# A change to a kernel

A Trainium2 kernel in raw Bass. Each change is traced through the code before it is run; then its result is given, and at the end why.

## The inputs

From the reference program:

~~~python
kernel_name = 'mk_dlrm_tower_d1_rec_r8_ea4f64'
~~~

The reference program's inputs, by name, type and shape:

~~~text
dense_ctx: float32 [1024, 16]
ids: int32 [1024, 32]
tbl_0: float32 [1000, 16]
tbl_1: float32 [12500, 16]
tbl_2: float32 [125000, 16]
tbl_3: float32 [12500, 16]
tbl_4: float32 [125000, 16]
tbl_5: float32 [1250, 16]
tbl_6: float32 [1000, 16]
tbl_7: float32 [1000, 16]
tbl_8: float32 [1250, 16]
tbl_9: float32 [125000, 16]
tbl_10: float32 [1000, 16]
tbl_11: float32 [12500, 16]
tbl_12: float32 [125000, 16]
tbl_13: float32 [125000, 16]
tbl_14: float32 [1000, 16]
tbl_15: float32 [1250, 16]
tbl_16: float32 [125000, 16]
tbl_17: float32 [12500, 16]
tbl_18: float32 [125000, 16]
tbl_19: float32 [12500, 16]
tbl_20: float32 [1000, 16]
tbl_21: float32 [12500, 16]
tbl_22: float32 [125000, 16]
tbl_23: float32 [125000, 16]
tbl_24: float32 [125000, 16]
tbl_25: float32 [1000, 16]
tbl_26: float32 [125000, 16]
tbl_27: float32 [1000, 16]
tbl_28: float32 [1250, 16]
tbl_29: float32 [1000, 16]
tbl_30: float32 [125000, 16]
tbl_31: float32 [12500, 16]
W_top1: float32 [208, 512]
b_top1: float32 [512]
W_top2: float32 [512, 256]
b_top2: float32 [256]
W_top3: float32 [256, 1]
L0_rec_W0: float32 [32, 32, 64]
L0_rec_W1: float32 [32, 64, 64]
L0_rec_W2: float32 [32, 64, 64]
~~~

## The kernel

This version passes the check below. Lines that stand in the diff are not repeated here, as marked.

~~~python
from contextlib import ExitStack
import concourse.bass as bass
from concourse import mybir
F32 = mybir.dt.float32
I32 = mybir.dt.int32
U32 = mybir.dt.uint32
ALU = mybir.AluOpType
RELU = mybir.ActivationFunctionType.Relu
AX_X = mybir.AxisListType.X
B, M, D = 1024, 32, 16
K = 64
# ... lines 12 to 21 stand in the diff
RING = 4
M_BUFS = 3
EDGE = 128
L0_UNITS = 2
PER_ITER = 2 * DVE_UNITS + L0_UNITS
F1, F2 = 512, 256
NCTX = 16
def build(nc, ids, limits, tables, wa, wb, w1, w2, wt1, bt1, wt2, bt2, wt3, dense, out):
    ctx = ExitStack()
    with ctx:
        def sb(name, shape, dt=F32):
            return ctx.enter_context(nc.sbuf_tensor(name, shape, dt))
        def pb(name, shape):
            return ctx.enter_context(nc.psum_tensor(name, shape, F32))
        def sem(name):
            return ctx.enter_context(nc.semaphore(name))
        x0_dram = nc.dram_tensor("x0_scratch", [NP, 2 * M, PAIR], F32).ap()
        ids_sb = sb("ids_sb", [128, NP * GPP], I32)
        lim_sb = sb("lim_sb", [128, 2])
        rows_sb = sb("rows_sb", [128, NP * GPP], U32)
        row_now = [sb(f"row_now{i}", [128, GPP], U32) for i in range(2)]
        gath = [sb(f"gath{i}", [128, GPP, D]) for i in range(2)]
        x_rep = sb("x_rep", [128, PAIR])
        x_rot = sb("x_rot", [128, 4, PAIR])
        x16 = sb("x16", [2 * M, 2, CHUNK])
        m_rep = sb("m_rep", [128, M_BUFS * T, PAIR])
        wa_sb = sb("wa_sb", [128, 5, K])
        wb_sb = sb("wb_sb", [128, 4, K])
        w0_sb = sb("w0_sb", [128, 4, K])
        w_sb = [None, sb("w1_sb", [128, 2, T, K]), sb("w2_sb", [128, 2, T, K])]
        b1_sb = sb("b1_sb", [128, F1 // 128])
        b2_sb = sb("b2_sb", [128, F2 // 128])
        wt3_sb = sb("wt3_sb", [128, F2 // 128])
        state = [sb(f"state{l}", [128, CHUNK]) for l in range(3)]
        z_sb = [sb(f"z{l}_sb", [128, NP, BC]) for l in range(3)]
        xb_pool = [sb(f"xb_pool{l}", [128, PAIR]) for l in range(2)]
        prod = sb("prod", [128, RING, 2, PAIR])
        prod16 = sb("prod16", [2 * M, CHUNK])
        prod_pool = sb("prod_pool", [128, POOL_UNITS, 2, PAIR])
        z01 = x_rot[:, 0, :]
        z2c = x_rot[0:K + NCTX, 1, :]
        wt2_sb = x_rot[:, 2, :].rearrange("p (c f) -> p c f", f=F2)
        wt1a = x_rot[:, 3, 0:F1]
        wt1b = x_rot[0:K + NCTX, 3, F1:2 * F1]
        h1 = prod[:, 0:2, :, :].rearrange("p a b c -> p (a b) c")
        h2 = prod[:, 2, :, :]
        y_sb = prod[0:1, 3, 0, :]
        rep = [pb(f"rep{v}", [128, PAIR]) for v in range(2)]
        acc = [[pb("acc0", [128, CHUNK])] * 2, [pb(f"acc1_{i}", [128, CHUNK]) for i in range(2)],
               [pb("acc2", [128, CHUNK])] * 2]
        top = [rep[0][:, 0:CHUNK], rep[0][:, CHUNK:PAIR], rep[1][:, 0:CHUNK], rep[1][:, CHUNK:PAIR]]
        ids_in = sem("ids_in")
        w0_in = sem("w0_in")
        w1_in = sem("w1_in")
        w2_in = sem("w2_in")
        top_in = sem("top_in")
        rows_ready = sem("rows_ready")
        w0_summed = sem("w0_summed")
        w0_ready = sem("w0_ready")
        rows_staged = sem("rows_staged")
# ... lines 82 to 87 stand in the diff
        unit_ready = sem("unit_ready")
        unit_used = sem("unit_used")
        p16_ready = sem("p16_ready")
        p16_used = sem("p16_used")
        pool_ready = sem("pool_ready")
        pool_used = sem("pool_used")
        edge_ready = sem("edge_ready")
        rep_ready = sem("rep_ready")
        state_ready = [sem(f"state_ready{l}") for l in range(3)]
        z_ready = [sem(f"z_ready{l}") for l in range(3)]
        xb_ready = [sem(f"xb_ready{l}") for l in range(2)]
        sp_passed = sem("sp_passed")
        pool_passed = sem("pool_passed")
        z_in = [sem(f"z_in{i}") for i in range(2)]
        top_ready = sem("top_ready")
        top_read = sem("top_read")
        h2_ready = sem("h2_ready")
        y_done = sem("y_done")
        y_ready = sem("y_ready")
        out_done = sem("out_done")
        def after(eng, s, count):
            if isinstance(count, int) and count <= 0:
                return
            eng.wait_ge(s, count)
        def apart(eng, mark, s, count):
            eng.wait_ge(s, count)
            if not isinstance(count, int):
                eng.sem_inc(mark, 1)
        def units_before(p):
            if isinstance(p, int) and p == 0:
                return L0_UNITS
            return PER_ITER * p + L0_UNITS - DVE_UNITS - (L0_UNITS if isinstance(p, int) and p == NP else 0)
        def layer2_at(p):
            if isinstance(p, int) and p == NP:
                return 0
            return L0_AT if isinstance(p, int) and p == NP - 1 else L2_AT
        def slot_of(p, par, n):
            if isinstance(p, int):
                return (units_before(p) + n) % RING
            return (PER_ITER * par + L0_UNITS - DVE_UNITS + n) % RING
# ... lines 128 to 144 stand in the diff
            with eng.Fori(first // 2, last // 2) as s:
                for par in range(2):
                    body(2 * s + par, par, s)
            for p in range(last, NP + 1):
                body(p, p % 2, p // 2)
        block = ctx.enter_context(nc.Block())
        @block.sync
        def _(sp):
            sp.dma_start(ids_sb[:, :], ids).then_inc(ids_in, 16)
            sp.dma_start(lim_sb[:, :], limits).then_inc(ids_in, 16)
            sp.dma_start(wa_sb[:, :, :], wa).then_inc(w0_in, 16)
            sp.dma_start(wb_sb[:, :, :], wb).then_inc(w0_in, 16)
            sp.dma_start(w_sb[1][:, :, :, :], w1).then_inc(w1_in, 16)
            sp.dma_start(w_sb[2][:, :, :, :], w2).then_inc(w2_in, 16)
            def store_x0(p, par, s):
                apart(sp, sp_passed, gathered[par], 16 * GPP * (s + 1))
                for q in range(Q):
                    dst = x0_dram[p, :, PAIR // Q * q:PAIR // Q * (q + 1)].rearrange("(again m) c -> m again c", again=2)
# ... lines 163 to 182 stand in the diff
                    dst = m_rep[M * q:M * q + M, first:first + T, :] if isinstance(p, int) else \
                        m_rep[M * q:M * q + M, bass.ds(first, T), :]
# ... lines 185 to 205 stand in the diff
                peeled = isinstance(p, int)
                if not peeled or p + 1 < NP:
                    if not peeled or p > 1:
                        apart(sp, sp_passed, unit_ready, units_before(p))
                        apart(sp, sp_passed, pool_ready, pool_before(p))
                    load_m(p + 1, 1 - par)
                if not peeled or p + 2 < NP:
                    store_x0(p + 2, par, s + 1)
                    apart(sp, sp_passed, unit_ready, units_before(p) + L2_AT)
                    apart(sp, sp_passed, p16_ready, p + 2)
                    load_x(p + 2)
            pairs(sp, body, 2, NP - 2)
            sp.wait_ge(unit_ready, units_before(NP - 2) + L2_AT)
            sp.wait_ge(p16_ready, NP)
            for src, dst in ((wt1[0:2 * K, :], wt1a), (wt1[2 * K:3 * K + NCTX, :], wt1b), (wt2, wt2_sb), (wt3, wt3_sb[:, :]),
                             (bt1, b1_sb[:, :]), (bt2, b2_sb[:, :]), (dense, z2c[K:K + NCTX, :])):
                sp.dma_start(dst, src).then_inc(top_in, 16)
            for half in range(2):
                ps = slice(NP // 2 * half, NP // 2 * half + NP // 2)
                for l, dst in ((0, z01[0:K, :]), (1, z01[K:2 * K, :]), (2, z2c[0:K, :])):
                    sp.wait_ge(z_ready[l], ps.stop)
# ... lines 227 to 233 stand in the diff
        def _(pool):
            pool.wait_ge(rows_ready, 1)
            def stage(p, par):
                if isinstance(p, int):
                    src = rows_sb[:, GPP * p:GPP * p + GPP]
                else:
                    src = rows_sb[:, bass.ds(p * GPP, GPP)]
                nc.gpsimd.tensor_copy(row_now[par][:, :], src).then_inc(rows_staged, 1)
                apart(pool, pool_passed, rows_staged, p + 1)
            def gather(par, first, count):
                for g in range(first, first + count):
                    pool.indirect_dma_start(
                        out=gath[par][:, g, :], out_offset=None, in_=tables,
                        in_offset=bass.IndirectOffsetOnAxis(ap=row_now[par][:, g:g + 1], axis=0),
                    ).then_inc(gathered[par], 16)
# ... lines 249 to 256 stand in the diff
                    hi = PAIR - EDGE if u == POOL_UNITS - 1 else PAIR
                    nc.gpsimd.tensor_tensor(
# ... lines 259 to 281 stand in the diff
            dve.wait_ge(ids_in, 32)
            nc.vector.tensor_scalar(rows_sb[:, :], ids_sb[:, :], lim_sb[:, 0:1], lim_sb[:, 1:2],
                                    ALU.min, ALU.add).then_inc(rows_ready, 1)
            dve.wait_ge(w0_in, 32)
            nc.vector.tensor_tensor(w0_sb[:, :, :], wa_sb[:, 0:4, :], wb_sb[:, :, :], ALU.add).then_inc(w0_summed, 1)
            dve.wait_ge(w0_summed, 1)
            nc.vector.tensor_copy(w0_sb[0:M, 0, :], wa_sb[0:M, 0, :]).then_inc(w0_ready, 1)
            def unit(number, slot, in0, in1):
                after(dve, unit_used, number - RING + 1)
# ... lines 291 to 304 stand in the diff
            def sum_d(l, p):
                dve.wait_ge(state_ready[l], p + 1)
                if isinstance(p, int):
                    dst = z_sb[l][:, p, :]
                else:
                    dst = z_sb[l][:, bass.ds(p, 1), :].rearrange("k o b -> k (o b)")
                nc.vector.tensor_reduce(out=dst, in_=state[l][:, :].rearrange("k (b d) -> k b d", d=D),
                                        op=ALU.add, axis=AX_X).then_inc(z_ready[l], 1)
            def edge(p, pool_number):
                after(dve, pool_used, pool_number)
                lo = PAIR - EDGE
                nc.vector.tensor_tensor(prod_pool[:, POOL_UNITS - 1, :, lo:PAIR], m_tiles(p, T - 2, 2, lo, PAIR),
                                        rep[1][:, None, lo:PAIR].to_broadcast([128, 2, EDGE]),
# ... lines 318 to 327 stand in the diff
                    unit(number + u, (slot + u) % RING, m_tiles(p, t, 2), rep[v])
                    if u == ORDER0:
# ... lines 330 to 344 stand in the diff
                    layer(1, p, before, slot_of(p, par, 0), reps_before(p) - 1, sums, pool_before(p))
                if not peeled or p + 1 < NP:
                    layer0(p + 1, before + L0_AT, slot_of(p, par, L0_AT))
                if not peeled or p > 0:
                    at = layer2_at(p)
                    sums = {1: (1, p - 1)}
                    if peeled and p == NP:
                        sums[4] = (2, p - 2)
                    layer(2, p - 1, before + at, slot_of(p, par, at), reps_before(p) + 1, sums,
# ... lines 354 to 381 stand in the diff
                before = units_before(p)
                if not peeled or p > 0:
# ... lines 384 to 413 stand in the diff
                    relu_state(2, p - 2, 1 - par)
                if not peeled or 0 < p != NP - 1:
                    act.wait_ge(unit_used, before + layer2_at(p) + DVE_UNITS)
                    relu_state(2, p - 1, par)
            pairs(act, body, 2, NP - 2)
            act.wait_ge(top_in, 7 * 16)
            g = 0
            for half in range(2):
                for mt in range(F1 // 128):
                    act.wait_ge(top_ready, g + 1)
                    nc.scalar.activation(h1[:, mt, CHUNK * half:CHUNK * half + CHUNK], top[g % 4], RELU,
                                         bias=b1_sb[:, mt:mt + 1]).then_inc(top_read, 1)
                    g += 1
            for half in range(2):
                for mt in range(F2 // 128):
                    act.wait_ge(top_ready, g + 1)
# ... lines 430 to 459 stand in the diff
                    if isinstance(u, str):
                        u = int(u[1:])
                        if u == POOL_UNITS - 1:
# ... lines 463 to 492 stand in the diff
            pe.wait_ge(top_in, 7 * 16)
            g = 0
            for half in range(2):
                pe.wait_ge(z_in[half], 6 * 16)
                cols = slice(CHUNK * half, CHUNK * half + CHUNK)
                for mt in range(F1 // 128):
                    f = slice(128 * mt, 128 * mt + 128)
                    after(pe, top_read, g - 3)
                    nc.tensor.matmul(top[g % 4], wt1a[:, f], z01[:, cols], start=True, stop=False)
                    nc.tensor.matmul(top[g % 4], wt1b[:, f], z2c[:, cols], start=False, stop=True).then_inc(top_ready, 1)
                    g += 1
            for half in range(2):
                cols = slice(CHUNK * half, CHUNK * half + CHUNK)
                for mt in range(F2 // 128):
                    pe.wait_ge(top_read, max(g - 3, (half + 1) * (F1 // 128)))
                    for kt in range(F1 // 128):
                        last = nc.tensor.matmul(top[g % 4], wt2_sb[:, kt, 128 * mt:128 * mt + 128], h1[:, kt, cols],
# ... lines 510 to 523 stand in the diff
    from concourse.bass_utils import run_bass_kernel_spmd
    nc = bacc.Bacc("TRN2", target_bir_lowering=False, num_devices=1)
    tbls = [np.asarray(inputs[f"tbl_{f}"]) for f in range(M)]
    sizes = np.array([t.shape[0] for t in tbls])
    firsts = np.concatenate([[0], np.cumsum(sizes)[:-1]])
    h = np.arange(M)
    rot = (h[None, :] + np.arange(17)[:, None]) % M
    w0 = np.asarray(inputs["L0_rec_W0"])
    first_term = w0[h[None, :], rot]
    second_term = w0[rot[:16], h[None, :]]
    def quadrants(a):
        return a.reshape(-1, Q, M, K).transpose(1, 2, 0, 3).reshape(Q * M, -1, K)
    wa = np.zeros((Q * M, 5, K), np.float32)
    wa[:, 0:4] = quadrants(first_term[:16])
    wa[0:2 * M, 4] = np.tile(first_term[16], (2, 1))
    def by_tile(w):
        w = np.asarray(w).reshape(T, Q, 2, M, K).transpose(1, 3, 2, 0, 4)
# ... lines 541 to 547 stand in the diff
        "tables": np.concatenate(tbls, axis=0),
        "wa": wa,
        "wb": quadrants(second_term),
        "w1": by_tile(inputs["L0_rec_W1"]),
        "w2": by_tile(inputs["L0_rec_W2"]),
        "wt1": np.asarray(inputs["W_top1"]),
        "bt1": by_column(inputs["b_top1"], F1 // 128),
        "wt2": np.asarray(inputs["W_top2"]).reshape(F1 // 128, 128, F2).transpose(1, 0, 2),
        "bt2": by_column(inputs["b_top2"], F2 // 128),
        "wt3": by_column(inputs["W_top3"], F2 // 128),
        "dense": np.asarray(inputs["dense_ctx"]).T,
    }
    arrays, aps = {}, []
    for name, a in args.items():
        a = np.ascontiguousarray(a)
        arrays[f"in_{name}"] = a
        aps.append(nc.dram_tensor(f"in_{name}", a.shape, mybir.dt.from_np(a.dtype), kind="ExternalInput").ap())
    aps.append(nc.dram_tensor("out_y", (B, 1), F32, kind="ExternalOutput").ap())
    build(nc, *aps)
    r = run_bass_kernel_spmd(nc, [arrays], core_ids=[0])
    return r.results[0]["out_y"]
~~~

## The check

Each version is built for the chip and then run in the instruction-level simulator with its race detector on. The run must end, and the outputs must be finite and agree with the reference within bounds. A version can fail by a data race, a semaphore race, a deadlock, NaN or inf, wrong values, a read of memory that it has not written, or a refusal by the build. The simulator fills memory that was never written with NaN and refuses most reads of bytes that still belong to an earlier tile. The race detector takes semaphore waits and drains, with what follows from them, as order. Queue order serves between TensorE's matmuls and transposes, except in the row-tile case below; on another engine it does not order a compute instruction's write after an earlier compute instruction's read, whatever the distance. It also counts as data races, when nothing orders them, two engines on one PSUM bank and 32-partition quadrant, reads included; two matmuls from different row tiles of one tiling mode into one bank and quadrant; and two Pool instructions in which different Q7 cores both read or both write the same 16 partitions, the cores being counted from each operand's start partition. A wait on an engine's compute instruction covers its earlier compute instructions. Most reads of SBUF or PSUM bytes last written under another tensor's name are refused, padding included.

## Change 1, to the kernel above

~~~diff
--- before.py
+++ after.py
@@ -12,10 +12,12 @@
 Q = 4
 CHUNK = 512
 PAIR = 2 * CHUNK
+HC = CHUNK // 2
 NP = B * D // PAIR
 BC = CHUNK // D
 GPP = 2 * BC // Q
 HG = GPP // 2
+LEAD = 4
 T = M // Q
 DVE_UNITS = 6
 POOL_UNITS = 2
@@ -82,6 +84,11 @@
         gathered = [sem(f"gathered{i}") for i in range(2)]
         x0_stored = sem("x0_stored")
         x_first = sem("x_first")
+        stored_first = sem("stored_first")
+        p16_first = sem("p16_first")
+        layer0_first = sem("layer0_first")
+        rep_first = sem("rep_first")
+        xb_first = sem("xb_first")
         m_first = sem("m_first")
         x_in = sem("x_in")
         m_in = [sem(f"m_in{i}") for i in range(2)]
@@ -128,17 +135,26 @@
         def pool_before(p):
             return 0 if isinstance(p, int) and p == 0 else 2 * POOL_UNITS * p - POOL_UNITS
         L0_AT, L2_AT = DVE_UNITS, DVE_UNITS + L0_UNITS
+        FIRST = [(0, 0, 0, 0), (1, 0, 0, 0), (1, 0, 0, 4), (0, 1, 0, 0), (1, 0, 1, 0), (1, 1, 0, 0), (1, 1, 0, 4),
+                 (1, 1, 1, 0)]
+        FIRST_HALF1 = 3
         ORDER0 = T // 2
         assert 2 * PER_ITER % RING == 0
         def reps_before(p):
-            if isinstance(p, int) and p == 0:
-                return 2
-            return 4 * p - (2 if isinstance(p, int) and p == NP else 0)
+            return 4 * p - 2 - (2 if isinstance(p, int) and p == NP else 0)
         def edges_before(p):
-            return pool_before(p) // POOL_UNITS if isinstance(p, int) else 2 * p - 1
+            return 2 * p - 2
         def m_tiles(p, t, n, lo=0, hi=PAIR):
             first = p % M_BUFS * T + t
             return m_rep[:, first:first + n, lo:hi] if isinstance(p, int) else m_rep[:, bass.ds(first, n), lo:hi]
+        def halves(tiles):
+            return tiles.rearrange("p t (s c) -> p (t s) c", c=CHUNK)
+        def chunk_of(p, ap, a):
+            if isinstance(p, int) and p == 0:
+                return ap.rearrange("p (h a c) -> p a h c", h=2, a=2)[:, a]
+            return ap[:, CHUNK * a:CHUNK * a + CHUNK]
+        def in_chunk(p, ap):
+            return ap.rearrange("p (h c) -> p h c", h=2) if isinstance(p, int) and p == 0 else ap
         def pairs(eng, body, first, last):
             for p in range(first):
                 body(p, p % 2, p // 2)
@@ -163,20 +179,16 @@
                     src = gath[par][M * q:M * q + M, :, :].rearrange("m g d -> m (g d)")
                     sp.dma_start(dst, src[:, None, :].to_broadcast([M, 2, PAIR // Q])).then_inc(x0_stored, 16)
                 apart(sp, sp_passed, x0_stored, 64 * (p + 1))
-            def load_rotated(p, q, first, tiles, signal):
-                rows = x0_dram[p, q + Q * first:q + Q * first + 1, :]
-                src = bass.AP(rows.tensor, rows.offset, [[PAIR, M], [Q * PAIR, tiles], [1, PAIR]])
-                sp.dma_start(x_rot[M * q:M * q + M, first:first + tiles, :], src).then_inc(signal, 16)
-            def load_16(p, a):
-                rows = x0_dram[p, 0:1, CHUNK * a:CHUNK * a + CHUNK]
-                src = bass.AP(rows.tensor, rows.offset, [[PAIR, M], [M // 2 * PAIR, 2], [1, CHUNK]])
-                sp.dma_start(x16[M * a:M * a + M, :, :], src).then_inc(x_in, 16)
             def load_x(p):
                 for q in range(Q):
                     sp.dma_start(x_rep[M * q:M * q + M, :], x0_dram[p, 0:M, :]).then_inc(x_in, 16)
-                    load_rotated(p, q, 0, T // 2, x_in)
+                    rows = x0_dram[p, q:q + 1, :]
+                    src = bass.AP(rows.tensor, rows.offset, [[PAIR, M], [Q * PAIR, T // 2], [1, PAIR]])
+                    sp.dma_start(x_rot[M * q:M * q + M, :, :], src).then_inc(x_in, 16)
                 for a in range(2):
-                    load_16(p, a)
+                    rows = x0_dram[p, 0:1, CHUNK * a:CHUNK * a + CHUNK]
+                    src = bass.AP(rows.tensor, rows.offset, [[PAIR, M], [M // 2 * PAIR, 2], [1, CHUNK]])
+                    sp.dma_start(x16[M * a:M * a + M, :, :], src).then_inc(x_in, 16)
             def load_m(p, par):
                 for q in range(Q):
                     first = p % M_BUFS * T
@@ -185,21 +197,31 @@
                     rows = x0_dram[p, q:q + 1, :]
                     src = bass.AP(rows.tensor, rows.offset, [[0, M], [Q * PAIR, T], [1, PAIR]])
                     sp.dma_start(dst, src).then_inc(m_in[par], 16)
-            store_x0(0, 0, 0)
-            for q in range(Q):
-                sp.dma_start(x_rep[M * q:M * q + M, :], x0_dram[0, 0:M, :]).then_inc(x_first, 16)
-                load_rotated(0, q, 0, 2, x_first)
-            for q in range(Q):
-                load_rotated(0, q, 2, 2, x_in)
-            for a in range(2):
-                load_16(0, a)
-            for t, signal in ((0, m_first), (T // 2, m_in[0])):
+            for h, stored, x_sem, m_sem in ((0, stored_first, x_first, m_first), (1, x0_stored, x_in, m_in[0])):
+                cols = slice(CHUNK * h, CHUNK * h + CHUNK)
+                sp.wait_ge(gathered[0], 16 * HG * (h + 1))
                 for q in range(Q):
-                    rows = x0_dram[0, Q * t + q:Q * t + q + 1, :]
-                    src = bass.AP(rows.tensor, rows.offset, [[0, M], [Q * PAIR, T // 2], [1, PAIR]])
-                    sp.dma_start(m_rep[M * q:M * q + M, t:t + T // 2, :], src).then_inc(signal, 16)
+                    run = CHUNK // Q
+                    dst = x0_dram[0, :, CHUNK * h + run * q:CHUNK * h + run * q + run]
+                    src = gath[0][M * q:M * q + M, HG * h:HG * h + HG, :].rearrange("m g d -> m (g d)")
+                    sp.dma_start(dst.rearrange("(again m) c -> m again c", again=2),
+                                 src[:, None, :].to_broadcast([M, 2, run])).then_inc(stored, 16)
+                sp.wait_ge(stored, 64)
+                for q in range(Q):
+                    sp.dma_start(x_rep[M * q:M * q + M, cols], x0_dram[0, 0:M, cols]).then_inc(x_sem, 16)
+                    rows = x0_dram[0, q:q + 1, cols]
+                    src = bass.AP(rows.tensor, rows.offset, [[PAIR, M], [Q * PAIR, T // 2], [1, CHUNK]])
+                    sp.dma_start(x_rot[M * q:M * q + M, :, cols], src).then_inc(x_sem, 16)
+                for a in range(2):
+                    rows = x0_dram[0, 0:1, CHUNK * h + HC * a:CHUNK * h + HC * a + HC]
+                    src = bass.AP(rows.tensor, rows.offset, [[PAIR, M], [M // 2 * PAIR, 2], [1, HC]])
+                    sp.dma_start(x16[M * a:M * a + M, :, HC * h:HC * h + HC], src).then_inc(x_sem, 16)
+                for q in range(Q):
+                    rows = x0_dram[0, q:q + 1, cols]
+                    src = bass.AP(rows.tensor, rows.offset, [[0, M], [Q * PAIR, T], [1, CHUNK]])
+                    sp.dma_start(m_rep[M * q:M * q + M, 0:T, cols], src).then_inc(m_sem, 16)
             store_x0(1, 1, 0)
-            sp.wait_ge(unit_ready, L0_UNITS)
+            sp.wait_ge(unit_ready, FIRST_HALF1 + 1)
             sp.wait_ge(p16_ready, 1)
             load_x(1)
             def body(p, par, s):
@@ -227,7 +249,7 @@
                     v = dst.rearrange("k (p a b) -> k p a b", a=2, b=BC)
                     for a in range(2):
                         sp.dma_start(v[:, ps, a, :], z_sb[l][K * a:K * a + K, ps, :]).then_inc(z_in[half], 16)
-            sp.wait_ge(y_ready, 2)
+            sp.wait_ge(y_ready, Q)
             sp.dma_start(out.rearrange("b one -> one b"), y_sb).then_inc(out_done, 16)
             sp.wait_ge(out_done, 16)
         @block.gpsimd
@@ -249,8 +271,25 @@
             for p in range(2):
                 stage(p, p)
                 gather(p, 0, GPP)
+            def first_product(h):
+                pool.wait_ge(m_in[0] if h else m_first, 64)
+                pool.wait_ge(xb_first, h + 1)
+                cols = slice(CHUNK * h, CHUNK * h + CHUNK)
+                nc.gpsimd.tensor_tensor(
+                    halves(prod_pool[:, h]), m_rep[:, T // 2:T, cols],
+                    xb_pool[0][:, None, cols].to_broadcast([128, T // 2, CHUNK]), ALU.mult,
+                ).then_inc(pool_ready, 1)
+            first_product(0)
+            pool.wait_ge(x0_stored, 64)
+            stage(2, 0)
+            gather(0, 0, HG // 2)
+            first_product(1)
+            gather(0, HG // 2, GPP - HG // 2)
+            pool.wait_ge(x0_stored, 128)
+            stage(3, 1)
+            gather(1, 0, LEAD)
             def products(l, p, number):
-                apart(pool, pool_passed, xb_ready[l - 1], p + 1)
+                apart(pool, pool_passed, xb_ready[l - 1], p if l == 1 else p + 1)
                 for u in range(POOL_UNITS):
                     if not isinstance(number, int) or number + u - POOL_UNITS + 1 > 0:
                         apart(pool, pool_passed, pool_used, number + u - POOL_UNITS + 1)
@@ -259,23 +298,22 @@
                         prod_pool[:, u, :, 0:hi], m_tiles(p, T - 2 * POOL_UNITS + 2 * u, 2, 0, hi),
                         xb_pool[l - 1][:, None, 0:hi].to_broadcast([128, 2, hi]), ALU.mult,
                     ).then_inc(pool_ready, 1)
-            pool.wait_ge(x0_stored, 64)
-            stage(2, 0)
-            gather(0, 0, HG)
             def body(p, par, s):
                 peeled = isinstance(p, int)
+                if peeled and p == 0:
+                    return
                 if not peeled or p < NP:
                     apart(pool, pool_passed, m_in[par], 64 * (s + 1))
                     products(1, p, pool_before(p))
                 if not peeled or p + 2 < NP:
-                    done = HG // 2 if peeled and p == 1 else HG
-                    gather(par, done, GPP - done)
-                if not peeled or p > 0:
-                    products(2, p - 1, pool_before(p) + (POOL_UNITS if not peeled or p < NP else 0))
+                    gather(par, LEAD, HG)
+                products(2, p - 1, pool_before(p) + (POOL_UNITS if not peeled or p < NP else 0))
+                if not peeled or p + 2 < NP:
+                    gather(par, LEAD + HG, GPP - HG - LEAD)
                 if not peeled or p + 3 < NP:
                     pool.wait_ge(x0_stored, 64 * (p + 2))
                     stage(p + 3, 1 - par)
-                    gather(1 - par, 0, HG // 2 if peeled and p == 0 else HG)
+                    gather(1 - par, 0, LEAD)
             pairs(pool, body, 2, NP - 4)
         @block.vector
         def _(dve):
@@ -291,14 +329,8 @@
                 nc.vector.tensor_tensor(prod[:, slot, :, :], in0, in1[:, None, :].to_broadcast([128, 2, PAIR]),
                                         ALU.mult).then_inc(unit_ready, 1)
             def layer0(p, number, slot):
-                first = isinstance(p, int) and p == 0
-                if first:
-                    dve.wait_ge(x_first, 128)
-                else:
-                    dve.wait_ge(x_in, 160 * p + 96)
+                dve.wait_ge(x_in, 160 * (p + 1))
                 for u in range(L0_UNITS):
-                    if first and u == 1:
-                        dve.wait_ge(x_in, 96)
                     unit(number + u, (slot + u) % RING, x_rot[:, 2 * u:2 * u + 2, :], x_rep)
                 after(dve, p16_used, p)
                 nc.vector.tensor_tensor(prod16[:, :], x16[:, 0, :], x16[:, 1, :], ALU.mult).then_inc(p16_ready, 1)
@@ -318,10 +350,7 @@
                                         ALU.mult).then_inc(edge_ready, 1)
             def layer(l, p, number, slot, reps, sums, pool_number):
                 dve.wait_ge(rep_ready, reps)
-                first_load = l == 1 and isinstance(p, int) and p == 0
                 for u in range(DVE_UNITS):
-                    if first_load and u == T // 4:
-                        dve.wait_ge(m_in[0], 64)
                     if u == ORDER0:
                         dve.wait_ge(rep_ready, reps + 1)
                     v, t = divmod(2 * u, T)
@@ -330,15 +359,31 @@
                         edge(p, pool_number)
                     if u in sums:
                         sum_d(*sums[u])
-            layer0(0, 0, 0)
+            for n, (l, h, v, t) in enumerate(FIRST):
+                cols = slice(CHUNK * h, CHUNK * h + CHUNK)
+                if l == 0:
+                    dve.wait_ge(x_in if h else x_first, 160)
+                    in0, in1 = x_rot[:, :, cols], x_rep[:, cols]
+                else:
+                    dve.wait_ge(m_in[0] if h else m_first, 64)
+                    dve.wait_ge(rep_first, 2 * h + v + 1)
+                    in0, in1 = m_rep[:, t:t + T // 2, cols], rep[v][:, cols]
+                after(dve, unit_used, n - RING + 1)
+                nc.vector.tensor_tensor(halves(prod[:, n % RING]), in0,
+                                        in1[:, None, :].to_broadcast([128, T // 2, CHUNK]),
+                                        ALU.mult).then_inc(unit_ready, 1)
+                if l == 0:
+                    half = slice(HC * h, HC * h + HC)
+                    nc.vector.tensor_tensor(prod16[:, half], x16[:, 0, half], x16[:, 1, half],
+                                            ALU.mult).then_inc(p16_ready if h else p16_first, 1)
+            sum_d(0, 0)
             def body(p, par, s):
                 peeled = isinstance(p, int)
                 before = units_before(p)
-                if not peeled or p < NP:
-                    if peeled and p == 0:
-                        dve.wait_ge(m_first, 64)
-                    else:
-                        dve.wait_ge(m_in[par], 64 * (s + 1))
+                if peeled and p == 0:
+                    pass
+                elif not peeled or p < NP:
+                    dve.wait_ge(m_in[par], 64 * (s + 1))
                     sums = {2: (0, p)}
                     if not peeled or p > 1:
                         sums[3] = (2, p - 2)
@@ -354,28 +399,40 @@
                           pool_before(p) + (POOL_UNITS if not peeled or p < NP else 0))
             pairs(dve, body, 2, NP - 2)
             sum_d(2, NP - 1)
+            dve.wait_ge(top_ready, 2 * (F1 + F2) // 128 + 1)
+            for j in range(2, Q):
+                nc.vector.tensor_copy(y_sb[:, B // Q * j:B // Q * j + B // Q],
+                                      top[0][M * j:M * j + 1, 0:B // Q]).then_inc(y_ready, 1)
         @block.scalar
         def _(act):
             def relu_state(l, p, par):
                 after(act, z_ready[l], p)
                 nc.scalar.activation(state[l][:, :], acc[l][par][:, :], RELU).then_inc(state_ready[l], 1)
-            def order0(l, par):
+            def order0(l, p, par):
                 for a in range(2):
                     for c in range(2):
-                        last = nc.scalar.activation(rep[0][K * c:K * c + K, CHUNK * a:CHUNK * a + CHUNK],
-                                                    acc[l][par][K * a:K * a + K, :], RELU)
+                        last = nc.scalar.activation(chunk_of(p, rep[0][K * c:K * c + K, :], a),
+                                                    in_chunk(p, acc[l][par][K * a:K * a + K, :]), RELU)
                 last.then_inc(rep_ready, 1)
-            def order1(l, par, dst):
+            def order1(l, p, par, dst):
                 for a in range(2):
                     for q in range(Q):
                         h = K * a + M * ((q + 1) % 2)
-                        last = nc.scalar.activation(dst[M * q:M * q + M, CHUNK * a:CHUNK * a + CHUNK],
-                                                    acc[l][par][h:h + M, :], RELU)
+                        last = nc.scalar.activation(chunk_of(p, dst[M * q:M * q + M, :], a),
+                                                    in_chunk(p, acc[l][par][h:h + M, :]), RELU)
                 return last
-            act.wait_ge(p16_used, 1)
-            order0(0, 0)
-            order1(0, 0, xb_pool[0]).then_inc(xb_ready[0], 1)
-            order1(0, 0, rep[1]).then_inc(rep_ready, 1)
+            for h in range(2):
+                act.wait_ge(p16_used if h else layer0_first, 1)
+                src = slice(HC * h, HC * h + HC)
+                for v, dst, signal in ((0, rep[0], rep_first), (1, rep[1], rep_first), (1, xb_pool[0], xb_first)):
+                    for a in range(2):
+                        cols = slice(CHUNK * h + HC * a, CHUNK * h + HC * a + HC)
+                        rows = K if v == 0 else M
+                        for c in range(128 // rows):
+                            k = K * a + (0 if v == 0 else M * ((c + 1) % 2))
+                            last = nc.scalar.activation(dst[rows * c:rows * c + rows, cols],
+                                                        acc[0][0][k:k + rows, src], RELU)
+                    last.then_inc(signal, 1)
             relu_state(0, 0, 0)
             def body(p, par, s):
                 peeled = isinstance(p, int)
@@ -384,30 +441,29 @@
                     act.wait_ge(unit_used, (units_before(p - 1) if peeled else before - PER_ITER) + DVE_UNITS)
                     if not peeled or p > 1:
                         act.wait_ge(pool_ready, pool_before(p))
-                    order1(1, 1 - par, xb_pool[1]).then_inc(xb_ready[1], 1)
+                    order1(1, p - 1, 1 - par, xb_pool[1]).then_inc(xb_ready[1], 1)
                     made = before - DVE_UNITS if peeled and p == NP else before
                     act.wait_ge(unit_ready, made + ORDER0)
-                    order0(1, 1 - par)
+                    order0(1, p - 1, 1 - par)
                     act.wait_ge(edge_ready, edges_before(p) + (0 if peeled and p == NP else 1))
                     act.wait_ge(unit_ready, made + DVE_UNITS)
-                    order1(1, 1 - par, rep[1]).then_inc(rep_ready, 1)
+                    order1(1, p - 1, 1 - par, rep[1]).then_inc(rep_ready, 1)
                     relu_state(1, p - 1, 1 - par)
                 if not peeled or p + 1 < NP:
                     act.wait_ge(p16_used, p + 2)
                     if peeled and p == 0:
                         act.wait_ge(unit_ready, before + DVE_UNITS)
-                        act.wait_ge(edge_ready, 1)
-                        order0(0, par)
+                        order0(0, p + 1, par)
                         act.wait_ge(pool_ready, POOL_UNITS)
-                        order1(0, par, xb_pool[0]).then_inc(xb_ready[0], 1)
+                        order1(0, p + 1, par, xb_pool[0]).then_inc(xb_ready[0], 1)
                     else:
                         act.wait_ge(pool_ready, pool_before(p) + POOL_UNITS)
-                        order1(0, par, xb_pool[0]).then_inc(xb_ready[0], 1)
+                        order1(0, p + 1, par, xb_pool[0]).then_inc(xb_ready[0], 1)
                         act.wait_ge(unit_ready, before + L2_AT + ORDER0)
-                        order0(0, par)
+                        order0(0, p + 1, par)
                         act.wait_ge(edge_ready, edges_before(p) + 2)
                         act.wait_ge(unit_ready, before + L2_AT + DVE_UNITS)
-                    order1(0, par, rep[1]).then_inc(rep_ready, 1)
+                    order1(0, p + 1, par, rep[1]).then_inc(rep_ready, 1)
                     relu_state(0, p + 1, par)
                 if peeled and p == NP:
                     act.wait_ge(unit_used, before)
@@ -430,30 +486,30 @@
                     nc.scalar.activation(h2[:, mt, CHUNK * half:CHUNK * half + CHUNK], top[g % 4], RELU,
                                          bias=b2_sb[:, mt:mt + 1]).then_inc(top_read, 1)
                     g += 1
-            for half in range(2):
-                act.wait_ge(top_ready, g + 1)
-                nc.scalar.copy(y_sb[:, CHUNK * half:CHUNK * half + CHUNK], top[g % 4][0:1, :]).then_inc(y_ready, 1)
-                g += 1
+            act.wait_ge(top_ready, g + 1)
+            for j in range(2):
+                nc.scalar.copy(y_sb[:, B // Q * j:B // Q * j + B // Q],
+                               top[0][M * j:M * j + 1, 0:B // Q]).then_inc(y_ready, 1)
         @block.tensor
         def _(pe):
-            def add_tiles(bank, tiles, ws, start, stop):
+            def add_tiles(p, bank, tiles, ws, start, stop):
                 for i, w in enumerate(ws):
                     for a in range(2):
                         last = nc.tensor.matmul(bank[K * a:K * a + K, :], w,
-                                                tiles[i][:, CHUNK * a:CHUNK * a + CHUNK],
+                                                chunk_of(p, tiles[i], a),
                                                 start=start and i == 0, stop=stop and i == len(ws) - 1)
                 return last
             def layer0(p, number, slot):
                 for u in range(L0_UNITS):
                     pe.wait_ge(unit_ready, number + u + 1)
-                    add_tiles(acc[0][0], [prod[:, (slot + u) % RING, i, :] for i in range(2)],
+                    add_tiles(p, acc[0][0], [prod[:, (slot + u) % RING, i, :] for i in range(2)],
                               [w0_sb[:, 2 * u + i, :] for i in range(2)], u == 0, False).then_inc(unit_used, 1)
                 pe.wait_ge(p16_ready, p + 1)
                 for a in range(2):
                     last = nc.tensor.matmul(acc[0][0][K * a:K * a + K, :], wa_sb[M * a:M * a + M, 4, :],
                                             prod16[M * a:M * a + M, :], start=False, stop=True)
                 last.then_inc(p16_used, 1)
-            def layer(l, bank, number, slot, pool_number, edges):
+            def layer(l, p, bank, number, slot, pool_number, edges):
                 order = [0, 1, 2, 3, "p0", 4, "p1", 5]
                 for k, u in enumerate(order):
                     first, final = k == 0, k == len(order) - 1
@@ -463,30 +519,56 @@
                             pe.wait_ge(edge_ready, edges)
                         pe.wait_ge(pool_ready, pool_number + u + 1)
                         t = T - 2 * POOL_UNITS + 2 * u
-                        add_tiles(bank, [prod_pool[:, u, i, :] for i in range(2)],
+                        add_tiles(p, bank, [prod_pool[:, u, i, :] for i in range(2)],
                                   [w_sb[l][:, 1, t + i, :] for i in range(2)], first, final).then_inc(pool_used, 1)
                     else:
                         v, t = divmod(2 * u, T)
                         pe.wait_ge(unit_ready, number + u + 1)
-                        add_tiles(bank, [prod[:, (slot + u) % RING, i, :] for i in range(2)],
+                        add_tiles(p, bank, [prod[:, (slot + u) % RING, i, :] for i in range(2)],
                                   [w_sb[l][:, v, t + i, :] for i in range(2)], first, final).then_inc(unit_used, 1)
             pe.wait_ge(w0_ready, 1)
-            layer0(0, 0, 0)
             pe.wait_ge(w1_in, 16)
             pe.wait_ge(w2_in, 16)
+            def add_half(bank, h, tiles, ws, start, stop):
+                for i, w in enumerate(ws):
+                    for a in range(2):
+                        last = nc.tensor.matmul(bank[K * a:K * a + K, HC * h:HC * h + HC], w,
+                                                tiles[:, i, HC * a:HC * a + HC],
+                                                start=start and i == 0, stop=stop and i == len(ws) - 1)
+                return last
+            def first_pool(h, stop):
+                pe.wait_ge(pool_ready, h + 1)
+                add_half(acc[1][0], h, halves(prod_pool[:, h]), [w_sb[1][:, 1, T // 2 + i, :] for i in range(T // 2)],
+                         False, stop).then_inc(pool_used, 1)
+            for n, (l, h, v, t) in enumerate(FIRST):
+                if n == len(FIRST) - 1:
+                    first_pool(1, False)
+                pe.wait_ge(unit_ready, n + 1)
+                ws = [(w_sb[l][:, v, t + i, :] if l else w0_sb[:, i, :]) for i in range(T // 2)]
+                add_half(acc[l][0], h, halves(prod[:, n % RING]), ws, (v, t) == (0, 0),
+                         n == len(FIRST) - 1).then_inc(unit_used, 1)
+                if l == 0:
+                    pe.wait_ge(p16_ready if h else p16_first, 1)
+                    for a in range(2):
+                        last = nc.tensor.matmul(acc[0][0][K * a:K * a + K, HC * h:HC * h + HC],
+                                                wa_sb[M * a:M * a + M, 4, :],
+                                                prod16[M * a:M * a + M, HC * h:HC * h + HC], start=False, stop=True)
+                    last.then_inc(p16_used if h else layer0_first, 1)
+                elif (h, v) == (0, 1):
+                    first_pool(0, True)
             def body(p, par, s):
                 peeled = isinstance(p, int)
                 before = units_before(p)
-                if not peeled or p < NP:
+                if not peeled or 0 < p < NP:
                     after(pe, state_ready[1], p - 1)
-                    layer(1, acc[1][par], before, slot_of(p, par, 0), pool_before(p), edges_before(p) + 1)
+                    layer(1, p, acc[1][par], before, slot_of(p, par, 0), pool_before(p), edges_before(p) + 1)
                 if not peeled or p + 1 < NP:
                     pe.wait_ge(state_ready[0], p + 1)
                     layer0(p + 1, before + L0_AT, slot_of(p, par, L0_AT))
                 if not peeled or p > 0:
                     after(pe, state_ready[2], p - 1)
                     at = layer2_at(p)
-                    layer(2, acc[2][0], before + at, slot_of(p, par, at),
+                    layer(2, p - 1, acc[2][0], before + at, slot_of(p, par, at),
                           pool_before(p) + (POOL_UNITS if not peeled or p < NP else 0),
                           edges_before(p) + (2 if not peeled or p < NP else 1))
             pairs(pe, body, 2, NP - 2)
@@ -510,14 +592,13 @@
                                                 start=kt == 0, stop=kt == F1 // 128 - 1)
                     last.then_inc(top_ready, 1)
                     g += 1
-            for half in range(2):
-                cols = slice(CHUNK * half, CHUNK * half + CHUNK)
-                pe.wait_ge(top_read, 2 * (F1 // 128) + (half + 1) * (F2 // 128))
-                for kt in range(F2 // 128):
-                    last = nc.tensor.matmul(top[g % 4][0:1, :], wt3_sb[:, kt:kt + 1], h2[:, kt, cols],
+            pe.wait_ge(top_read, g)
+            for kt in range(F2 // 128):
+                for j in range(Q):
+                    last = nc.tensor.matmul(top[0][M * j:M * j + 1, 0:B // Q], wt3_sb[:, kt:kt + 1],
+                                            h2[:, kt, B // Q * j:B // Q * j + B // Q],
                                             start=kt == 0, stop=kt == F2 // 128 - 1)
-                last.then_inc(top_ready, 1)
-                g += 1
+            last.then_inc(top_ready, 1)
 def kernel(**inputs):
     import numpy as np
     import concourse.bacc as bacc
@@ -541,7 +622,11 @@
         return np.stack([w[q][:, [q % 2, 1 - q % 2]] for q in range(Q)]).reshape(128, 2, T, K)
     def by_column(v, n):
         return np.asarray(v).reshape(n, 128).T
-    ids = np.asarray(inputs["ids"]).reshape(NP, Q, GPP, M).transpose(1, 3, 0, 2).reshape(128, -1)
+    ids = np.asarray(inputs["ids"])
+    first = ids[:2 * BC].reshape(2, 2, 2, HG, M)
+    rest = ids.reshape(NP, Q, GPP, M)[1:]
+    ids = np.concatenate([first.transpose(0, 2, 4, 1, 3).reshape(128, 1, GPP),
+                          rest.transpose(1, 3, 0, 2).reshape(128, NP - 1, GPP)], 1).reshape(128, -1)
     args = {
         "ids": ids,
         "limits": np.tile(np.stack([sizes - 1, firsts], 1).astype(np.float32), (Q, 1)),
~~~

### Trace

1. Hunks in order.
- Constants HC = 256 and LEAD = 4, and five new semaphores: `stored_first`, `p16_first`, `layer0_first`, `rep_first`, `xb_first`.
- `FIRST` (8 units), `FIRST_HALF1`, `reps_before`, `edges_before`, `halves`, `chunk_of`, `in_chunk`.
- SP: pair 0 is stored and loaded in two column halves, and `y_ready` is awaited at Q.
- Pool: `first_product(0/1)` on `prod_pool`, and gathers re-split.
- DVE: a `FIRST` loop on `prod`, `x_rot`, `rep`; two copies into `y_sb`.
- ACT: pair 0's order0/order1 by halves out of `acc[0][0]`.
- PE: `add_half`, `first_pool`, a `FIRST` loop into `acc[0][0]` and `acc[1][0]`, and a last layer in four quadrants of `top[0]`.
- Host: pair 0's ids reordered.

2. Sizes. BC = 32, GPP = 16, HG = 8, PAIR = 1024. `halves(prod[:, n % RING])` turns [128,2,1024] into [128,4,512], and the inputs `x_rot[:, :, cols]` and `m_rep[:, t:t+4, cols]` are [128,4,512]. Shapes agree.

3. Does the id order match the half layout? Column CHUNK*h + 128*q holds eight samples of quarter q. `acc` half a = q//2, columns 256h onward, so the sample is 32a + 16h + 8(q%2) + g. The host's `reshape(2, 2, 2, HG, M)` with `transpose(0, 2, 4, 1, 3)` yields exactly (a, q%2, m, h, g). `chunk_of` and `in_chunk` use the same split for p = 0. The values fit.

4. Unit counts. `FIRST` makes 8 units, and `layer0(1, before + L0_AT)` starts at 2 + 6 = 8, slot 0. units_before(1) = 10. Pool makes 2, and pool_before(1) = 2. Edges start at 0 for p = 1, as `return 2 * p - 2` gives. For rep, p = 0 leaves one order0 and one order1, 2 in all, and reps_before(1) = 2. `xb_ready[0]` reaches 1 for pair 1, matching `p if l == 1`. These counts close.

5. SP loads. `x_first` and `x_in` get 10 DMAs each, 160; `m_first` and `m_in[0]` get 64 each. DVE waits for 160 and 64. Could load_x(1) overwrite x_rep early? It sits behind `sp.wait_ge(unit_ready, FIRST_HALF1 + 1)`, so n = 3 has finished reading, and `p16_ready` covers `x16`. Could load_m(2) feed Pool's wait on `m_in[0]` at 64? SP's store_x0(2) first needs `gathered[0]` at 512, and those gathers are issued after `first_product(1)` has waited. Closed.

6. SP's `sp.wait_ge(gathered[0], 16 * HG * (h + 1))` is 128 at h = 0. Pool issues `gather(p, 0, GPP)`, 16 gathers on `gathered[0]` with no wait between. The Trainium skill's page on DMA says that DMAs in flight on one semaphore can fill a count before the earlier one has fully landed. Increments of gathers 8 to 15 can therefore help to meet 128 while a share of gathers 0 to 7 is outstanding; the store then reads `gath[0][..., 0:8, :]`. This is a partial count on a shared semaphore, unlike the full totals elsewhere. It is a weakness, either a semaphore race or an unordered read of `gath`.

7. PE on `acc[0][0]`. It is `pb("acc0", [128, CHUNK])`, 512 fp32, one bank. n = 0 (0,0,0,0) fills columns 0:256 on partitions 0:128, then the prod16 matmuls increment `layer0_first`. ACT at h = 0 waits `layer0_first` and reads `acc[0][0][k:k + rows, 0:256]` three times over: for rep[0] (`rep_first` 1), rep[1] (`rep_first` 2) and xb_pool[0] (`xb_first` 1). That is 4 + 8 + 8 = 20... rows is K for v = 0, so c runs 2 and a runs 2: 4; for v = 1, c runs 4: 8, twice. Total 20.

8. When may PE write that bank again? At n = 3, (0,1,0,0): `add_half(acc[0][0], 1, ...)` writes columns 256:512 on partitions 0:64 and 64:128, every quadrant. Its only wait is `pe.wait_ge(unit_ready, 4)`.
DVE before unit 3: n = 1 and n = 2 have (h, v) = (0, 0), so they wait `rep_first` at 2*0 + 0 + 1 = 1. n = 3 takes the `l == 0` branch: `x_in` 160 only, and `after(dve, unit_used, 0)` waits for nothing. So unit_ready 4 implies only the first four ACT reads.

9. Does some other line order ACT's remaining 16 reads before n = 3? `rep_first` 2 is first awaited by DVE at n = 4. `xb_first` is awaited by Pool, whose product PE awaits in `first_pool(0, True)`, after n = 4. Both come after n = 3. ACT's `p16_used` wait is on the other side of the write. No order exists.

10. The columns are disjoint, but the Trainium skill's PSUM page says that two engines on one bank and 32-partition quadrant collide whatever the addresses, reads by ScalarE against TensorE writes included. Followed to a failure: ACT reads of `acc[0][0]` for rep[1] and xb_pool[0] are unordered with the matmuls of n = 3.

11. Has_written at n = 3: start clears bits of the bank, but half 0's group is complete and its data stay. For acc[1][0], half 1 starts at n = 5, after `first_pool(0, True)` ended half 0. That is sound.

12. The tail. Matmuls write partitions 0, 32, 64, 96 of `top[0]`, one group per quadrant. PE waits `top_read` 12; ACT and DVE wait 13. ACT reads quadrants 0 and 1, DVE 2 and 3, so no collision. `y_ready` needs all 4. For pair 0, `add_tiles` pairs a [64,512] output with a [.,2,256] moving operand: equal counts, and the Trainium skill does not say more.

13. Ranking. The bank conflict on `acc0` follows from the waits on every schedule in the detector's sense. The partial `gathered[0]` wait is met earlier, but whether it is named a semaphore race depends on how in-flight gathers on one queue are ordered; it could also be named a data race. The forecast is a data race, with a semaphore race next.

Verdict before the run: it fails with a data race (chance of passing: 6 in 100).

### Result

The version failed with a semaphore race.

~~~text
SemaphoreRace: SP (I-59) waits for semaphore $109 gathered0 >= 128, which can be met by Pool (I-436) (incremented it to 16), Pool (I-439) (incremented it to 32), Pool (I-442) (incremented it to 48), Pool (I-445) (incremented it to 64), Pool (I-448) (incremented it to 80), Pool (I-451) (incremented it to 96), Pool (I-454) (incremented it to 112), Pool (I-457) (incremented it to 128) and also by Pool (I-460) (incremented it to 144), Pool (I-463) (incremented it to 160), Pool (I-466) (incremented it to 176), Pool (I-469) (incremented it to 192), Pool (I-472) (incremented it to 208), Pool (I-475) (incremented it to 224), Pool (I-478) (incremented it to 240), Pool (I-481) (incremented it to 256): on hardware the wait may pass after either.
~~~

## Trying a fix

Step 6 found it: SP's `gathered0 >= 128` can be met by Pool's gathers I-460 to I-481, beyond the first eight ending at I-457. Pool must wait for 128 before the ninth. Steps 8 to 10's `acc0` collision also needs PE to wait for `xb_first`.

~~~diff
--- before.py
+++ after.py
@@ -271,5 +271,8 @@
             for p in range(2):
                 stage(p, p)
-                gather(p, 0, GPP)
+                gather(p, 0, HG)
+                if p == 0:
+                    pool.wait_ge(gathered[0], 16 * HG)
+                gather(p, HG, GPP - HG)
             def first_product(h):
                 pool.wait_ge(m_in[0] if h else m_first, 64)
@@ -545,4 +548,6 @@
                     first_pool(1, False)
                 pe.wait_ge(unit_ready, n + 1)
+                if n == FIRST_HALF1:
+                    pe.wait_ge(xb_first, 1)
                 ws = [(w_sb[l][:, v, t + i, :] if l else w0_sb[:, i, :]) for i in range(T // 2)]
                 add_half(acc[l][0], h, halves(prod[:, n % RING]), ws, (v, t) == (0, 0),
~~~

The later eight increments now follow the eight that SP counts, and the total stays 256. `xb_first` 1 comes after all twenty ACT reads of half 0 and before PE's matmuls of n = 3. ACT needs only `layer0_first` from n = 0 for it, so no cycle arises. The second `xb_first` increment follows PE's wait through `p16_used`. The remaining risk is a fault in the left-out lines or in the new tail, hidden so far. Chance of passing: 84 in 100.

The patched version passed the check.

The run confirms that the patched version, not run on a chip, passes. It does not test the two waits separately. Both faults are cured. Pool's wait gives up the overlap of the first eight gathers with the later ones, and PE's gives up that of ACT's half-0 reads with unit 3's matmuls. "Pool must wait" is too strong: a semaphore of their own for the first eight, with later counts on `gathered[0]` adjusted, would also serve.

## Why change 1 failed

The Trainium skill's DMA page gives the rule: a DMA's engines finish independently, so a later DMA's early increments can fill the count for an earlier one. A later increment is harmless only when it is ordered after the wait or after the increments that the wait counted. The original kernel was protected by waiting for the full 256. A chip could be harmed: the half-0 store could copy `gath[0]` columns that have not landed. That page records such stale data on trn2.

For the second fault, which no run reported, the skill's PSUM page makes a bank and a 32-partition quadrant the unit of collision, so disjoint columns do not help. Before the change, ACT read `acc0` only after `act.wait_ge(p16_used, 1)`, and PE wrote it again only after `state_ready[0]`, which follows those reads.

The trace in hindsight. Step 6 found the exact line and mechanism but called it only "a weakness, either a semaphore race or an unordered read". Step 13 then placed it second, although it granted that it "is met earlier". It assumed that the verdict hung on how in-flight gathers on one queue are ordered. The DMA page cited in step 6 settles that: completions are not ordered. The message shows that a wait which different increments can meet is reported as a semaphore race.

Step 5's "those gathers are issued after `first_product(1)`" is loose: `gather(0, 0, HG // 2)` issues four of the 16 before it. The remaining 12 follow it, so its conclusion stands.

The second fault, in steps 7 to 10, agrees with the printed waits: only four of the 20 ACT reads are ordered before unit 3's matmuls on `acc0`.

To carry over. When a change splits a wait on a DMA semaphore into partial counts, check that every later increment on that semaphore is ordered after the partial wait or after the increments it counts. If one is not, the count does not name the DMAs that landed.
